# Batched loading of the per-tile expert numbers on the tensor and vector engines, with the vector engine's tile loop unrolled to match

A Trainium2 kernel in raw Bass, reviewed for correctness before it was run.

## The reference

~~~python
import numpy as np
import jax
import jax.numpy as jnp
def _softmax(x, axis=-1):
    return jax.nn.softmax(x, axis=axis)
def _gelu(x):
    return jax.nn.gelu(x, approximate=True)
def _silu(x):
    return jax.nn.silu(x)
def _sigmoid(x):
    return jax.nn.sigmoid(x)
def _layernorm(x, axis=-1, eps=1e-05):
    m = jnp.mean(x, axis=axis, keepdims=True)
    v = jnp.var(x, axis=axis, keepdims=True)
    return (x - m) / jnp.sqrt(v + eps)
def _scatter_add(tgt, idx, src, axis=0):
    return tgt.at[idx].add(src)
def _segment_sum(src, seg, n):
    return jax.ops.segment_sum(src, seg, n)
kernel_name = 'mk_early_fusion_d1_tok_img1024_r4_2feb24'
def setup_inputs(seed: int=0):
    np.random.seed(seed)
    _w = jnp.asarray
    def _rec_inputs():
        import jax
        import jax.numpy as jnp
        _rk = jax.random.key(seed)
        x = -0.00016672 + 0.999947 * jax.random.normal(jax.random.fold_in(_rk, 1), (16, 3, 96, 96), jnp.float32)
        txt = 0.00213415 + 1.41303 * jax.random.normal(jax.random.fold_in(_rk, 2), (16, 77, 256), jnp.float32)
        return (x, txt)
    x, txt = _rec_inputs()
    def _L0_tok_setup():
        import jax, jax.numpy as jnp
        import numpy as np
        EMBED_DIM = 256
        IMAGE_SIZE = 96
        CHANNELS = 3
        PATCH = 16
        NUM_PATCHES = (IMAGE_SIZE // PATCH) ** 2
        PATCH_DIM = PATCH * PATCH * CHANNELS
        def _patchify(x, patch):
            B, C, H, W = x.shape
            hp, wp = (H // patch, W // patch)
            x = x.reshape(B, C, hp, patch, wp, patch)
            x = x.transpose(0, 2, 4, 1, 3, 5)
            return x.reshape(B, hp * wp, C * patch * patch)
        key = jax.random.key(seed)
        k_x, k_w, k_b, k_cls, k_pos = jax.random.split(key, 5)
        x = jax.random.normal(k_x, (64, CHANNELS, IMAGE_SIZE, IMAGE_SIZE), dtype=jnp.float32)
        W = jax.random.normal(k_w, (EMBED_DIM, PATCH_DIM), dtype=jnp.float32) / np.sqrt(PATCH_DIM)
        b = jax.random.normal(k_b, (EMBED_DIM,), dtype=jnp.float32) * 0.01
        cls_token = jax.random.normal(k_cls, (1, 1, EMBED_DIM), dtype=jnp.float32)
        pos_embedding = jax.random.normal(k_pos, (1, 1 + NUM_PATCHES, EMBED_DIM), dtype=jnp.float32)
        return {'x': x, 'W': W, 'b': b, 'cls_token': cls_token, 'pos_embedding': pos_embedding}
    _L0_tok_all = _L0_tok_setup()
    _L0_tok_in = {k: v for k, v in _L0_tok_all.items() if k in ('W', 'b', 'cls_token', 'pos_embedding')}
    del _L0_tok_all
    def _L0_attn_setup():
        import jax, jax.numpy as jnp
        import numpy as np
        B, T, D = (4, 1024, 256)
        EPS = 1e-06
        key = jax.random.key(seed)
        ks = jax.random.split(key, 9)
        s = 0.02
        f32 = jnp.float32
        return {'x_seq': jax.random.normal(ks[0], (B, T, D), f32), 'W_q': jax.random.normal(ks[1], (D, D), f32) * s, 'b_q': jax.random.normal(ks[2], (D,), f32) * s, 'W_k': jax.random.normal(ks[3], (D, D), f32) * s, 'b_k': jax.random.normal(ks[4], (D,), f32) * s, 'W_v': jax.random.normal(ks[5], (D, D), f32) * s, 'b_v': jax.random.normal(ks[6], (D,), f32) * s, 'W_a': jax.random.normal(ks[7], (D, D), f32) * s, 'b_a': jax.random.normal(ks[8], (D,), f32) * s}
    _L0_attn_all = _L0_attn_setup()
    _L0_attn_in = {k: v for k, v in _L0_attn_all.items() if k in ('W_q', 'b_q', 'W_k', 'b_k', 'W_v', 'b_v', 'W_a', 'b_a')}
    del _L0_attn_all
    def _L0_ffn_setup():
        import jax, jax.numpy as jnp
        import numpy as np
        B, T, D, E, K = (2, 512, 256, 8, 2)
        H = 2 * D
        key = jax.random.key(seed)
        ks = jax.random.split(key, 5)
        s = 0.02
        return {'x': jax.random.normal(ks[0], (B, T, D), jnp.float32), 'Wr': jax.random.normal(ks[1], (D, E), jnp.float32) * s, 'br': jnp.zeros((E,), jnp.float32), 'W1': jax.random.normal(ks[2], (E, D, H), jnp.float32) * s, 'b1': jnp.zeros((E, H), jnp.float32), 'W2': jax.random.normal(ks[3], (E, H, D), jnp.float32) * s, 'b2': jnp.zeros((E, D), jnp.float32)}
    _L0_ffn_all = _L0_ffn_setup()
    _L0_ffn_in = {k: v for k, v in _L0_ffn_all.items() if k in ('Wr', 'br', 'W1', 'b1', 'W2', 'b2')}
    del _L0_ffn_all
    return {'x': x, 'txt': txt, 'L0_tok_W': _L0_tok_in['W'], 'L0_tok_b': _L0_tok_in['b'], 'L0_tok_cls_token': _L0_tok_in['cls_token'], 'L0_tok_pos_embedding': _L0_tok_in['pos_embedding'], 'L0_attn_W_q': _L0_attn_in['W_q'], 'L0_attn_b_q': _L0_attn_in['b_q'], 'L0_attn_W_k': _L0_attn_in['W_k'], 'L0_attn_b_k': _L0_attn_in['b_k'], 'L0_attn_W_v': _L0_attn_in['W_v'], 'L0_attn_b_v': _L0_attn_in['b_v'], 'L0_attn_W_a': _L0_attn_in['W_a'], 'L0_attn_b_a': _L0_attn_in['b_a'], 'L0_ffn_Wr': _L0_ffn_in['Wr'], 'L0_ffn_br': _L0_ffn_in['br'], 'L0_ffn_W1': _L0_ffn_in['W1'], 'L0_ffn_b1': _L0_ffn_in['b1'], 'L0_ffn_W2': _L0_ffn_in['W2'], 'L0_ffn_b2': _L0_ffn_in['b2']}
def reference(x, txt, L0_tok_W, L0_tok_b, L0_tok_cls_token, L0_tok_pos_embedding, L0_attn_W_q, L0_attn_b_q, L0_attn_W_k, L0_attn_b_k, L0_attn_W_v, L0_attn_b_v, L0_attn_W_a, L0_attn_b_a, L0_ffn_Wr, L0_ffn_br, L0_ffn_W1, L0_ffn_b1, L0_ffn_W2, L0_ffn_b2):
    import jax
    import jax.numpy as jnp
    def _L0_tok_ref(x, W, b, cls_token, pos_embedding):
        import jax, jax.numpy as jnp
        import numpy as np
        EMBED_DIM = 256
        IMAGE_SIZE = 96
        CHANNELS = 3
        PATCH = 16
        NUM_PATCHES = (IMAGE_SIZE // PATCH) ** 2
        PATCH_DIM = PATCH * PATCH * CHANNELS
        def _patchify(x, patch):
            B, C, H, W = x.shape
            hp, wp = (H // patch, W // patch)
            x = x.reshape(B, C, hp, patch, wp, patch)
            x = x.transpose(0, 2, 4, 1, 3, 5)
            return x.reshape(B, hp * wp, C * patch * patch)
        B = x.shape[0]
        patches = _patchify(x, PATCH)
        tokens = jnp.einsum('bnd,ed->bne', patches, W) + b
        cls = jnp.broadcast_to(cls_token, (B, 1, EMBED_DIM))
        out = jnp.concatenate([cls, tokens], axis=1)
        return out + pos_embedding
    def _L0_attn_ref(x_seq, W_q, b_q, W_k, b_k, W_v, b_v, W_a, b_a):
        import jax, jax.numpy as jnp
        import numpy as np
        B, T, D = (4, 1024, 256)
        EPS = 1e-06
        q = jax.nn.relu(x_seq @ W_q.T + b_q)
        k = jax.nn.relu(x_seq @ W_k.T + b_k)
        v = x_seq @ W_v.T + b_v
        A = jax.nn.sigmoid(x_seq @ W_a.T + b_a)
        log_g = jax.lax.cumsum(jnp.log(A + 1e-06), axis=1, reverse=True)
        wk = k * jnp.exp(log_g)
        scores = jnp.einsum('btd,bsd->bts', q, wk)
        Tn = x_seq.shape[1]
        mask = jnp.tril(jnp.ones((Tn, Tn), bool))
        scores = jnp.where(mask, scores, 0.0)
        num = jnp.einsum('bts,bsd->btd', scores, v)
        denom = scores.sum(-1, keepdims=True) + EPS
        return num / denom
    def _L0_ffn_ref(x, Wr, br, W1, b1, W2, b2):
        import jax, jax.numpy as jnp
        import numpy as np
        B, T, D, E, K = (2, 512, 256, 8, 2)
        H = 2 * D
        logits = jnp.einsum('btd,de->bte', x, Wr) + br
        topv, topi = jax.lax.top_k(logits, K)
        sel_mask = jax.nn.one_hot(topi, E, dtype=logits.dtype).sum(-2) > 0
        neg_inf = jnp.finfo(logits.dtype).min
        gates = jax.nn.softmax(jnp.where(sel_mask, logits, neg_inf), axis=-1)
        h = jax.nn.relu(jnp.einsum('btd,edh->bteh', x, W1) + b1)
        out = jnp.einsum('bte,bteh,ehd->btd', gates, h, W2)
        out = out + jnp.einsum('bte,ed->btd', gates, b2)
        return out
    h = _L0_tok_ref(x, L0_tok_W, L0_tok_b, L0_tok_cls_token, L0_tok_pos_embedding)
    h = jnp.concatenate([h, txt], axis=1)
    h = h + _L0_attn_ref(_layernorm(h, axis=-1), L0_attn_W_q, L0_attn_b_q, L0_attn_W_k, L0_attn_b_k, L0_attn_W_v, L0_attn_b_v, L0_attn_W_a, L0_attn_b_a)
    h = h + _L0_ffn_ref(_layernorm(h, axis=-1), L0_ffn_Wr, L0_ffn_br, L0_ffn_W1, L0_ffn_b1, L0_ffn_W2, L0_ffn_b2)
    return h
_drawn_inputs = setup_inputs
def setup_inputs(seed=0):
    import zlib
    import numpy as np
    out = dict(_drawn_inputs(seed))
    spreads = {'L0_ffn_br': (0.0, 0.1), 'L0_ffn_b1': (0.0, 0.514), 'L0_ffn_b2': (0.0, 0.1)}
    factors = {'L0_tok_b': 8.0,
     'L0_attn_W_q': 8.0,
     'L0_attn_b_q': 64.0,
     'L0_attn_W_k': 7.311,
     'L0_attn_b_k': 187.24,
     'L0_attn_b_v': 8.0,
     'L0_attn_W_a': 8.0,
     'L0_attn_b_a': 24.27}
    for name, (base, spread) in spreads.items():
        noise = np.random.default_rng([zlib.crc32(name.encode()), seed]).standard_normal(out[name].shape)
        drawn = base * np.exp(spread * noise) if base else spread * noise
        out[name] = jnp.asarray(drawn.astype(out[name].dtype))
    for name, factor in factors.items():
        out[name] = (out[name] * factor).astype(out[name].dtype)
    return out
~~~

## The kernel before

This version passed the check below.

Parts that the change does not touch are left out, as marked.

~~~python
from contextlib import ExitStack
import numpy as np
import concourse.bass as bass
from concourse import mybir
F32 = mybir.dt.float32
U32 = mybir.dt.uint32
BF16 = mybir.dt.bfloat16
F32R = mybir.dt.float32r
ALU = mybir.AluOpType
ACT = mybir.ActivationFunctionType
AX = mybir.AxisListType
P = 128
def fusion_block(nc, x, txt, tok_w, tok_b, cls_token, pos, w_q, b_q, w_k, b_k, w_v, b_v, w_a, b_a,
                 w_r, b_r, w_1, b_1, w_2, b_2, out):
    B, C, IMG, _ = x.shape
    _, TXT, D = txt.shape
    PATCH = 16
    SIDE = IMG // PATCH
    NP = SIDE * SIDE
    NI = NP + 1
    T = NI + TXT
    PD = tok_w.shape[1]
    KT = PD // P
    KD = D // P
    E, _, H = w_1.shape
    KH = H // P
    GB = 4
    NG = B // GB
    GT = GB * T
    ROWS = B * SIDE
    W3 = SIDE // 2
    CAP = -(-B * T // P)
    NBLK = E * CAP + 1
    NT = (2 * B * T - E) // P + E
    WCH = KD * H
    EMPTY = 1 << 20
    NX = 4
    UNROLL = 8
    RG = 2
    NR = B // RG
    LN_EPS, A_EPS, DEN_EPS = 1e-5, 1e-6, 1e-6
    with ExitStack() as ctx:
        def sb(name, shape, dt=F32):
            return ctx.enter_context(nc.sbuf_tensor(name, shape, dt))
        def sem(name):
            return ctx.enter_context(nc.semaphore(name))
        bank = [ctx.enter_context(nc.psum_tensor(f"bank{i}", [P, 512], F32)) for i in range(8)]
# ... lines 48 to 74 left out
        block_u = sb("block_u", [NT, 1], U32)
        expert_row = sb("expert_row", [1, NT + UNROLL], U32)
        ids_u = sb("ids_u", [NT, P], U32)
        ids_f = sb("ids_f", [NT, P])
# ... lines 79 to 84 left out
        b2_all = sb("b2_all", [P, E, D])
        gathered = sb("gathered", [P, NX, D])
        bias_cols = sb("bias_cols", [P, 3, KD])
        zeros = sb("zeros", [P, T])
# ... lines 89 to 97 left out
        def size(tensors):
            return sum(mybir.dt.size(dt) * int(np.prod(shape[1:])) for _, shape, dt in tensors)
        def shared(*lists):
            assert all(size(ts) <= size(lists[-1]) for ts in lists), [size(ts) for ts in lists]
            made = []
            for ts in lists[:-1]:
                with ExitStack() as inner:
                    made.append([inner.enter_context(nc.sbuf_tensor(*t)) for t in ts])
            return *made, [ctx.enter_context(nc.sbuf_tensor(*t)) for t in lists[-1]]
# ... lines 107 to 117 left out
        attention_only = [("tokT", [P, KD, B, NI], F32), ("wT", [P, 4, KD, D], F32), ("xT", [P, 2, KD, GT], F32),
                          ("aT", [P, KD, GT], F32), ("gT", [P, KD, GT], F32), ("kT", [P, 2, KD, GT], F32),
                          ("qT", [P, 2, KD, GT], F32), ("v", [T, 2 * GB, D + 1], F32), ("sT", [T, 2, T], F32),
                          ("y2T", [P, 2, KD, T], F32)]
        assert size(attention_only[:2]) <= size(weights) // E and size(attention_only[:5]) >= size(weights) // E
        assert size(attention_only[:6]) >= size(weights) // E * 2 and size(attention_only[:8]) >= size(weights) // E * 3
        (x_rows, x_cols, patches, tok_w_rows, tok_wT, _, tokT, wT, xT, aT, gT, kT, qT, v, sT, y2T), (back,), w_raw, (w_all,) = shared(
            patches_only + [("between", [P, gap_words], F32)] + attention_only,
            [("back", [T, 2, B, D], F32)], [(f"w_raw{e}", [P, 2, 2, WCH], F32) for e in range(E)], weights)
        x_tok = nc.dram_tensor("x_tok", [B * T + P, D], F32).ap()
        slot_ids = nc.dram_tensor("slot_ids", [NBLK * P, 1], U32).ap()
        y_tok = nc.dram_tensor("y_tok", [2 * B * T + NT * P, D], F32).ap()
# ... lines 130 to 132 left out
        iota_ready = sem("iota_ready")
        consts_ready = sem("consts_ready")
        tokw_in = sem("tokw_in")
        x_in = [sem(f"x_in{c}") for c in range(C)]
# ... lines 137 to 208 left out
        hhi_done = sem("hhi_done")
        hlo_done = sem("hlo_done")
        down_mm = sem("down_mm")
        y_done = sem("y_done")
        back_in = [sem(f"back_in{i}") for i in range(NG)]
        mixed = sem("mixed")
        stored = sem("stored")
        TURN, PROJ, SCORE, NUM, TURN2, ROUTER = 2, 6, 10, 11, 13, 14
        SLOTS = B + ROUTER + 2
        EARLY = E
        ORDER = (2, 1, 0)
        late = {B + PROJ + 1: EARLY, B + PROJ + 2: EARLY + 1, B + SCORE + 1: EARLY + 2, B + SCORE + 2: EARLY + 3,
                B + SCORE + 3: EARLY + 4, B + SCORE + 4: EARLY + 5}
        V_BANKS = (4, 2, 3, 4)
        NCH = 2 * E
        def w_part(n, part):
            return w_all[:, n // 2, part, n % 2, :]
        def raw_part(n):
            return w_raw[n // 2][:, 1, n % 2, :]
        NSETUP = 3 + C * 2 * 2 + 4
        block = ctx.enter_context(nc.Block())
        @block.sync
        def _(sp):
            for c in range(C):
                for r in range(SIDE):
                    sp.dma_start(x_rows[r * B:(r + 1) * B, c].rearrange("b y w -> b (y w)"),
                                 x[:, c, r * PATCH:(r + 1) * PATCH, :].rearrange("b y w -> b (y w)")).then_inc(x_in[c], 16)
            sp.dma_start(h[NI:T], txt.rearrange("b t d -> t b d")).then_inc(txt_in, 16)
            sp.wait_ge(zeroed, 2)
            sp.dma_start(x_tok[B * T:B * T + P], zero_rows[:]).then_inc(empty_in, 16)
            sp.dma_start(slot_ids.rearrange("(n p) a -> n (p a)", p=P), empty_ids[:]).then_inc(empty_in, 16)
            sp.dma_start(b1_all[:], b_1.rearrange("(a e) n -> a e n", a=1).to_broadcast([P, E, H])).then_inc(bias_in, 16)
            sp.dma_start(b2_all[:], b_2.rearrange("(a e) n -> a e n", a=1).to_broadcast([P, E, D])).then_inc(bias_in, 16)
            def load_matrix(n):
                m, w = (w_1, w_2)[n % 2], n // 2
                sp.dma_start(raw_part(n).rearrange("p (k n) -> p k n", k=(KD, KH)[n % 2]),
                             m[w].rearrange("(k p) n -> p k n", p=P)).then_inc(raw_in[n], 16)
            sp.wait_ge(tok_mm, 4)
            for n in range(EARLY):
                load_matrix(n)
            for b in range(B):
# ... lines 250 to 277 left out
        def _(pool):
# ... lines 279 to 284 left out
                               pattern=[[1, T]], channel_multiplier=-1).then_inc(causal_ready, 1)
            pool.iota(iota8[:], pattern=[[1, E]], base=0, channel_multiplier=0,
                      allow_small_or_imprecise_dtypes=True).then_inc(iota_ready, 1)
            pool.memset(neg_half[:], -0.5).then_inc(pool_step, 1)
            pool.memset(zero_rows[:], 0.0).then_inc(zeroed, 1)
            pool.iota(empty_ids[:], pattern=[[0, P]], base=EMPTY, channel_multiplier=0).then_inc(zeroed, 1)
            pool.memset(zeros[:], 0.0).then_inc(consts_ready, 1)
            pool.memset(v[:, :, D:D + 1], 1.0).then_inc(consts_ready, 1)
            pool.memset(sT[:], 0.0).then_inc(consts_ready, 1)
            pool.memset(tokT[:, :, :, 0:1], 0.0).then_inc(consts_ready, 1)
            pool.iota(payload[:], pattern=[[T, B], [B * T, 2]], base=0, channel_multiplier=1).then_inc(consts_ready, 1)
            pool.iota(region0[:], pattern=[[CAP * P, E]], base=0, channel_multiplier=0,
                      allow_small_or_imprecise_dtypes=True).then_inc(consts_ready, 1)
            pool.iota(tile_no[:], pattern=[[1, 1]], base=0, channel_multiplier=1,
                      allow_small_or_imprecise_dtypes=True).then_inc(consts_ready, 1)
            pool.iota(steps_of[:], pattern=[[P, CAP]], base=0, channel_multiplier=0,
                      allow_small_or_imprecise_dtypes=True).then_inc(consts_ready, 1)
            pool.iota(spare[:], pattern=[[P, NT]], base=2 * B * T, channel_multiplier=1,
                      allow_small_or_imprecise_dtypes=True).then_inc(consts_ready, 1)
            pool.memset(ones_b[:], 1.0).then_inc(consts_ready, 1)
            pool.memset(before[:], 1.0).then_inc(pool_step, 1)
            pool.wait_ge(pool_step, 2)
            pool.affine_select(out=before[:], in_=before[:], compare_op=ALU.is_gt, fill=0.0, base=0,
                               pattern=[[1, T]], channel_multiplier=-1).then_inc(consts_ready, 1)
            steps = 2
            def low_part(n):
                pool.wait_ge(hi_done, n + 1)
                pool.tensor_tensor(w_part(n, 1), raw_part(n), w_part(n, 0).bitcast(F32), ALU.subtract).then_inc(lo_done, 1)
            def put_ids(g):
                if g == 0:
                    pool.wait_ge(empty_in, 32)
                pool.wait_ge(dest_done, g + 1)
                for b in range(g * RG, (g + 1) * RG):
                    for k in range(2):
                        pool.indirect_dma_start(out=slot_ids, out_offset=bass.IndirectOffsetOnAxis(ap=dest[:, b, k:k + 1], axis=0),
                                                in_=payload[:, b, k:k + 1], in_offset=None).then_inc(ids_put, 16)
            def rstd(b, mv, r, done):
                nonlocal steps
                pool.tensor_scalar(r[:, b:b + 1], mv[:, b, 1:2], LN_EPS, None, ALU.add).then_inc(pool_step, 1)
                steps += 1
                pool.wait_ge(pool_step, steps)
                pool.tensor_tensor(r[:, b:b + 1], r[:, b:b + 1], neg_half[:], ALU.pow).then_inc(done, 1)
            for s in range(SLOTS):
# ... lines 328 to 333 left out
                g, i = (s - PROJ) // GB, (s - PROJ) % GB
                if 0 <= g < NG and i == 1:
                    pool.wait_ge(proj_done, 6 * g + 2)
                    pool.tensor_scalar(aT[:], aT[:], A_EPS, None, ALU.add).then_inc(a_done, 1)
                if 0 <= g < NG and i == 3:
                    pool.wait_ge(proj_done, 6 * g + 4)
                    pool.wait_ge(scan_done, g + 1)
                    pool.tensor_tensor(kT[:, g % 2], kT[:, g % 2], gT[:], ALU.mult).then_inc(wk_done, 1)
                if s >= ROUTER + RG and (s - ROUTER) % RG == 0 and (s - ROUTER) // RG <= NR:
                    put_ids((s - ROUTER) // RG - 1)
                if 4 <= s < 4 + EARLY:
# ... lines 345 to 347 left out
            pool.indirect_dma_start(out=ids_u[:], out_offset=None, in_=slot_ids.rearrange("(n p) a -> n (p a)", p=P),
                                    in_offset=bass.IndirectOffsetOnAxis(ap=block_u[:], axis=0)).then_inc(ids_in, 16)
            def gather(i):
                if i >= 2:
                    pool.wait_ge(got[i % 2], 16 * (i // 2))
                if i >= NX:
                    pool.wait_ge(tx_mm, i - NX + 1)
                pool.indirect_dma_start(out=gathered[:, i % NX, :], out_offset=None, in_=x_tok,
                                        in_offset=bass.IndirectOffsetOnAxis(ap=get_idx[:, i:i + 1], axis=0)).then_inc(got[i % 2], 16)
            pool.wait_ge(idx_done, 1)
            for i in range(2):
                pool.wait_ge(x_tok_put[i], 8 * B)
            pool.wait_ge(empty_in, 32)
            for i in range(NX + 2):
                gather(i)
            for i in range(NT):
                pool.wait_ge(y_done, i + 1)
                pool.indirect_dma_start(out=y_tok, out_offset=bass.IndirectOffsetOnAxis(ap=put_idx[:, i:i + 1], axis=0),
                                        in_=y_rows[:, i % 2], in_offset=None).then_inc(put[i % 2], 16)
                if i + NX + 2 < NT:
                    gather(i + NX + 2)
        def setup_tiles():
            tiles = []
# ... lines 371 to 377 left out
            for i in range(4):
                tiles.append((512, wT[:, i], None))
            return tiles
        def tile_view(n, width, parts):
            v_ = bank[n % 6][:, 0:width]
            if parts:
                return v_.rearrange("p (w r b) -> p w r b", w=parts, b=B)
            return v_.rearrange("p (k n) -> p k n", k=2)
        @block.scalar
        def _(act):
            act.dma_start(tok_w_rows[:], tok_w.rearrange("(m p) d -> p m d", p=P)).then_inc(tokw_in, 16)
            act.dma_start(w_rows[:, 0], w_q.rearrange("(m p) d -> p m d", p=P)).then_inc(w_in, 16)
            act.dma_start(w_rows[:, 1], w_k.rearrange("(m p) d -> p m d", p=P)).then_inc(w_in, 16)
            act.dma_start(w_rows[:, 2], w_a.rearrange("(m p) d -> p m d", p=P)).then_inc(w_in, 16)
            act.dma_start(w_rows[:, 3], w_v.rearrange("(m p) d -> p m d", p=P)).then_inc(w_in, 16)
            act.dma_start(pos_rows[:], pos[0]).then_inc(rows_in, 16)
            act.dma_start(add_rows[1:NI, :], tok_b.rearrange("(a d) -> a d", a=1).to_broadcast([NP, D])).then_inc(rows_in, 16)
            act.dma_start(add_rows[0:1, :], cls_token[0]).then_inc(rows_in, 16)
            with nc.allow_non_contiguous_dma(reason="biases"):
                for i, bias in enumerate((b_q, b_k, b_a)):
                    act.dma_start(bias_cols[:, i, :], bias.rearrange("(m p) -> p m", p=P)).then_inc(small_in, 16)
            act.dma_start(bv_all[:], b_v.rearrange("(a d) -> a d", a=1).to_broadcast([T, D])).then_inc(small_in, 16)
            act.dma_start(br_all[:], b_r.rearrange("(a d) -> a d", a=1).to_broadcast([T, E])).then_inc(small_in, 16)
            act.dma_start(wr[:], w_r.rearrange("(k p) e -> p k e", p=P)).then_inc(small_in, 16)
            for n, (width, dst, parts) in enumerate(setup_tiles()):
                if n % 2 == 0:
                    act.wait_ge(turned, n + 1)
                    nc.scalar.activation(dst, tile_view(n, width, parts), ACT.Copy).then_inc(moved_act, 1)
                if n == 2 + 12:
                    act.wait_ge(consts_ready, 11)
                    for j in range(4):
                        half, m = j // 2, j % 2
                        act.wait_ge(tok_mm, j + 1)
                        nc.scalar.activation(tokT[:, m, half * 8:half * 8 + 8, 1:NI],
                                             bank[6 + j % 2][:, 0:8 * NP].rearrange("p (b n) -> p b n", b=8),
                                             ACT.Copy).then_inc(tok_moved, 1)
            act.wait_ge(small_in, 16 * 6)
            def high_part(n):
                act.wait_ge(raw_in[n], 16)
                nc.scalar.activation(w_part(n, 0), raw_part(n), ACT.Copy).then_inc(hi_done, 1)
            def project(g, w):
                for m in range(KD):
                    j = 2 * ORDER.index(w) + m
                    act.wait_ge(proj_mm, 6 * g + j + 1)
                    dst = (qT[:, g % 2, m], kT[:, g % 2, m], aT[:, m])[w]
                    nc.scalar.activation(dst, bank[2 + m][:, 0:GT], ACT.Sigmoid if w == 2 else ACT.Relu,
                                         bias=bias_cols[:, w, m:m + 1]).then_inc(proj_done, 1)
            for s in range(SLOTS):
                if 0 <= s - TURN < B:
                    b = s - TURN
# ... lines 428 to 434 left out
                g, i = (s - PROJ) // GB, (s - PROJ) % GB
                if 0 <= g < NG and i < 3:
                    if i == 0 and g >= 1:
                        act.wait_ge(scan_done, g)
                    if i == 1 and g >= 2:
                        act.wait_ge(score_mm, GB * (g - 1))
                    project(g, ORDER[i])
# ... lines 442 to 457 left out
            nc.scalar.activation(gate2[:, 1], gap[:], ACT.Sigmoid, scale=-1.0).then_inc(gate_sig, 1)
            def high_x(i, par, first=False):
                act.wait_ge(tx_mm, i + 1)
                if not first:
                    act.wait_ge(up_mm, i - 1)
                nc.scalar.activation(xT_hi[:, par], bank[par][:, 0:D].rearrange("p (k t) -> p k t", k=KD), ACT.Copy).then_inc(xhi_done, 1)
            def high_h(i, par, first=False):
                act.wait_ge(th_mm, i + 1)
                if not first:
                    act.wait_ge(down_mm, i - 1)
                nc.scalar.activation(hT_hi[:, par], bank[4 + par][:, :].rearrange("p (k t) -> p k t", k=KH), ACT.Relu).then_inc(hhi_done, 1)
            high_x(0, 0, True)
            high_x(1, 1, True)
            high_h(0, 0, True)
            high_x(2, 0)
            high_h(1, 1, True)
            high_x(3, 1)
            with act.Fori(2, NT - 2, 2) as i:
                for u in range(2):
                    high_h(i + u, u)
# ... lines 478 to 481 left out
        def _(dve):
# ... lines 483 to 485 left out
                steps[0] += 1
                dve.wait_ge(dve_step, steps[0])
            def low_part(n):
                dve.wait_ge(hi_done, n + 1)
                nc.vector.tensor_tensor(w_part(n, 1), raw_part(n), w_part(n, 0).bitcast(F32), ALU.subtract).then_inc(lo_done, 1)
            dve.wait_ge(rows_in, 48)
            step(nc.vector.tensor_tensor(pos_rows[:], pos_rows[:], add_rows[:], ALU.add))
            dve.wait_ge(causal_ready, 1)
            nc.vector.tensor_copy(causal[:], causal_f[:]).then_inc(dve_step, 1)
            steps[0] += 1
            for c in range(C):
                dve.wait_ge(x_in[c], 16 * SIDE)
                nc.vector.tensor_copy(x_cols[:, c].rearrange("p w y x -> p y w x"),
                                      x_rows[:, c].rearrange("p y (w x) -> p y w x", x=PATCH)).then_inc(x_sorted, 1)
            for n, (width, dst, parts) in enumerate(setup_tiles()):
                if n % 2 == 1:
                    dve.wait_ge(turned, n + 1)
                    nc.vector.tensor_copy(dst, tile_view(n, width, parts)).then_inc(moved_dve, 1)
            dve.wait_ge(small_in, 16 * 6)
            dve.wait_ge(iota_ready, 1)
            dve.wait_ge(consts_ready, 11)
            dve.wait_ge(dve_step, steps[0])
            dve.wait_ge(txt_in, 16)
            def choose(g):
                dve.wait_ge(router_mm, (g + 1) * RG)
                nc.vector.tensor_tensor(logit[:], bank[0][0:T, 256:256 + RG * E].rearrange("t (b e) -> t b e", b=RG),
                                        br_all[:].rearrange("t (a e) -> t a e", a=1).to_broadcast([T, RG, E]), ALU.add).then_inc(logit_done, 1)
                dve.wait_ge(logit_done, g + 1)
                for i in range(RG):
                    ins = nc.vector.max(top8[:, g * RG + i], logit[:, i])
                step(ins)
                for i in range(RG):
                    ins = nc.vector.max_index(idx8[:, i], top8[:, g * RG + i], logit[:, i])
                step(ins)
                step(nc.vector.tensor_copy(idx_f[:], idx8[:, :, 0:2]))
                for k in range(2):
                    ins = nc.vector.tensor_tensor(picked[:, g % 2, k], iota8[:].rearrange("t (a e) -> t a e", a=1).to_broadcast([T, RG, E]),
                                                  idx_f[:, :, k:k + 1].to_broadcast([T, RG, E]), ALU.is_equal)
                step(ins)
                step(nc.vector.tensor_tensor(picked_b[:, g * RG:(g + 1) * RG], picked[:, g % 2, 0], picked[:, g % 2, 1], ALU.add))
                for b in range(g * RG, (g + 1) * RG):
# ... lines 527 to 542 left out
            for s in range(SLOTS):
# ... lines 544 to 587 left out
                g, i = (s - PROJ) // GB, (s - PROJ) % GB
                if 0 <= g < NG and i == 2:
                    dve.wait_ge(a_done, g + 1)
                    if g >= 1:
# ... lines 592 to 598 left out
                    ins.then_inc(scan_done, 1)
                if 0 <= g < NG and i == 3:
                    for b in range(g * GB, (g + 1) * GB):
                        dve.wait_ge(v_mm, b + 1)
                        if g >= 2:
                            dve.wait_ge(num_mm, b - 7)
                        nc.vector.tensor_tensor(v[:, b % (2 * GB), 0:D], bank[V_BANKS[b % GB]][0:T, 0:D], bv_all[:], ALU.add).then_inc(v_done, 1)
                if s >= ROUTER and (s - ROUTER) % RG == RG - 1 and (s - ROUTER) // RG < NR:
                    choose((s - ROUTER) // RG)
                if s >= ROUTER + RG and (s - ROUTER) % RG == 0 and (s - ROUTER) // RG <= NR:
                    place((s - ROUTER) // RG - 1)
                if s - 1 in late:
# ... lines 611 to 623 left out
            dve.wait_ge(expert_mm, 1)
            nc.vector.tensor_scalar(expert_row[:, 1:NT + 1], bank[4][0:1, 0:NT], float(E - 1), None, ALU.min).then_inc(expert_done, 1)
            dve.wait_ge(ids_in, 16)
            nc.vector.tensor_copy(ids_f[:], ids_u[:]).then_inc(ids_f_done, 1)
# ... lines 628 to 638 left out
                dve.wait_ge(x_tok_put[i], 8 * B)
            dve.wait_ge(expert_done, 1)
            def low_x(i, par):
                dve.wait_ge(xhi_done, i + 1)
                nc.vector.tensor_tensor(xT_lo[:, par], bank[par][:, 0:D].rearrange("p (k t) -> p k t", k=KD),
                                        xT_hi[:, par].bitcast(F32), ALU.subtract).then_inc(xlo_done, 1)
            def hidden(i, par, e, first=False):
                dve.wait_ge(up_mm, i + 1)
                if not first:
                    dve.wait_ge(th_mm, i - 1)
                nc.vector.tensor_tensor(h_rows[:, par], bank[2 + par][:, :], b1_all[:, e, :], ALU.add).then_inc(h_done, 1)
            def low_h(i, par):
                dve.wait_ge(hhi_done, i + 1)
                nc.vector.scalar_tensor_tensor(out=hT_lo[:, par], in0=bank[4 + par][:, :].rearrange("p (k t) -> p k t", k=KH), scalar=0.0,
                                               in1=hT_hi[:, par].bitcast(F32), op0=ALU.max, op1=ALU.subtract).then_inc(hlo_done, 1)
            def result(i, par, e, first=False, halves=None):
                dve.wait_ge(down_mm, i + 1)
                if not first:
                    dve.wait_ge(put[par], halves)
                nc.vector.tensor_tensor(y_rows[:, par], bank[6 + par][:, 0:D], b2_all[:, e, :], ALU.add).then_inc(y_done, 1)
            def expert(i):
                return dve.value_load(expert_row[0:1, bass.ds(i + 1, 1)], min_val=0, max_val=E - 1)
            low_x(0, 0)
            hidden(0, 0, expert(0), True)
            low_x(1, 1)
            low_h(0, 0)
            hidden(1, 1, expert(1), True)
            low_x(2, 0)
            low_h(1, 1)
            hidden(2, 0, expert(2))
            low_x(3, 1)
            result(0, 0, expert(0), True)
            low_h(2, 0)
            hidden(3, 1, expert(3))
            low_x(4, 0)
            result(1, 1, expert(1), True)
            with dve.Fori(3, NT - 3, 2) as i:
                for u in range(2):
                    par = (1 + u) % 2
                    low_h(i + u, par)
                    hidden(i + u + 1, 1 - par, expert(i + u + 1))
                    low_x(i + u + 2, par)
                    result(i + u - 1, 1 - par, expert(i + u - 1), halves=(i - 1) * 8)
            for i in range(NT - 3, NT):
                low_h(i, i % 2)
                if i + 1 < NT:
                    hidden(i + 1, (i + 1) % 2, expert(i + 1))
                if i + 2 < NT:
                    low_x(i + 2, i % 2)
                result(i - 1, (i - 1) % 2, expert(i - 1), halves=16 * ((i - 1) // 2))
            result(NT - 1, (NT - 1) % 2, expert(NT - 1), halves=16 * ((NT - 1) // 2))
            dve.wait_ge(gate_sig, 2)
            for g in range(NG):
                dve.wait_ge(back_in[g], 32)
                for k in range(2):
                    for b in range(g * GB, (g + 1) * GB):
                        ins = nc.vector.scalar_tensor_tensor(out=h[:, b, :], in0=back[:, k, b], scalar=gate2[:, k, b:b + 1],
                                                             in1=h[:, b, :], op0=ALU.mult, op1=ALU.add)
                        if k == 1:
                            ins.then_inc(mixed, 1)
                    if k == 0:
                        step(ins)
        @block.tensor
        def _(pe):
            pe.wait_ge(ident_ready, 1)
            def tile_free(n):
                if n >= 6:
                    m = n - 6
                    pe.wait_ge(moved_act if m % 2 == 0 else moved_dve, m // 2 + 1)
            pe.wait_ge(tokw_in, 16)
            n = 0
# ... lines 710 to 754 left out
            for s in range(SLOTS):
# ... lines 756 to 781 left out
                if 0 <= s - NUM < B:
# ... lines 783 to 787 left out
                    if ranked:
                        pe.wait_ge(slot_read, ranked)
                    nc.tensor.matmul(bank[6][0:T, 0:D + 1], sT[:, b % 2], v[:, b % (2 * GB), :], start=True, stop=True).then_inc(num_mm, 1)
                g, i = (s - PROJ) // GB, (s - PROJ) % GB
                if 0 <= g < NG and i < 3:
                    if i == 0:
                        pe.wait_ge(xT_done, GB * (g + 1))
                    for m in range(KD):
                        j = 6 * g + 2 * i + m
                        if j >= 2:
                            pe.wait_ge(proj_done, j - 1)
                        if i == 0 and g:
                            pe.wait_ge(v_done, GB * (g - 1) + 2 + m)
                        for k in range(KD):
                            ins = nc.tensor.matmul(bank[2 + m][:, 0:GT], wT[:, ORDER[i], k, m * P:(m + 1) * P], xT[:, g % 2, k, :],
                                                   start=(k == 0), stop=(k == KD - 1))
                        ins.then_inc(proj_mm, 1)
                if 0 <= g < NG and i == 3:
                    for c in range(GB):
                        if c in (1, 2):
# ... lines 808 to 822 left out
                if 0 <= s - ROUTER < B:
# ... lines 824 to 832 left out
                    ins.then_inc(router_mm, 1)
                if s >= ROUTER + RG and (s - ROUTER) % RG == 0 and (s - ROUTER) // RG <= NR:
                    g = (s - ROUTER) // RG - 1
                    pe.wait_ge(picked_done, g + 1)
                    pe.wait_ge(fin_done, min(B, s - NUM + 1))
                    for n, (ones, of) in enumerate(((before, picked_b), (ones_b, tally))):
                        ins = nc.tensor.matmul(bank[6][0:T, 320:320 + RG * E], ones[:],
                                               of[:, g * RG:(g + 1) * RG, :].rearrange("t b e -> t (b e)"), start=(n == 0), stop=(n == 1))
                    ins.then_inc(rank_mm, 1)
                    ranked = g + 1
            nc.tensor.matmul(bank[5][0:NT, 0:E], ones_b[:, 0:NT], tally[:, B, :], start=True, stop=True).then_inc(count_mm, 1)
            pe.wait_ge(block_done, 1)
            nc.tensor.transpose(bank[4][0:1, 0:NT], of_tile[:, 0:1], ident[0:NT, 0:NT]).then_inc(expert_mm, 1)
            pe.wait_ge(ids_f_done, 1)
            pe.wait_ge(slot_read, NR)
            nc.tensor.transpose(bank[6][:, 0:NT], ids_f[:], ident[0:NT, 0:NT]).then_inc(ids_mm, 1)
            def turn_x(i, par, buf, got_value, first=False):
                pe.wait_ge(got[par], got_value)
                if not first:
                    pe.wait_ge(xlo_done, i - 1)
                for k in range(KD):
                    ins = nc.tensor.transpose(bank[par][:, k * P:(k + 1) * P], gathered[:, buf, k * P:(k + 1) * P], ident[:])
                ins.then_inc(tx_mm, 1)
            PASSES = ((0, 0), (0, 1), (1, 0))
            def expert(i):
                return pe.value_load(expert_row[0:1, bass.ds(i + 1, 1)], min_val=0, max_val=E - 1)
            def up(i, par, e, first=False):
                pe.wait_ge(lo_done, 2 * e + 2)
                pe.wait_ge(xlo_done, i + 1)
                if not first:
                    pe.wait_ge(h_done, i - 1)
                for n, (a, c) in enumerate(PASSES):
                    for k in range(KD):
                        ins = nc.tensor.matmul(bank[2 + par][:, :], (xT_hi, xT_lo)[a][:, par, k, :], w_all[:, e, c, 0, k * H:(k + 1) * H],
                                               start=(n + k == 0), stop=(n == 2 and k == KD - 1))
                ins.then_inc(up_mm, 1)
            def turn_h(i, par, first=False):
                pe.wait_ge(h_done, i + 1)
                if not first:
                    pe.wait_ge(hlo_done, i - 1)
                for k in range(KH):
                    ins = nc.tensor.transpose(bank[4 + par][:, k * P:(k + 1) * P], h_rows[:, par, k * P:(k + 1) * P], ident[:])
                ins.then_inc(th_mm, 1)
            def down(i, par, e, first=False):
                pe.wait_ge(hlo_done, i + 1)
                if not first:
                    pe.wait_ge(y_done, i - 1)
                for n, (a, c) in enumerate(PASSES):
                    for k in range(KH):
                        ins = nc.tensor.matmul(bank[6 + par][:, 0:D], (hT_hi, hT_lo)[a][:, par, k, :], w_all[:, e, c, 1, k * D:(k + 1) * D],
                                               start=(n + k == 0), stop=(n == 2 and k == KH - 1))
                ins.then_inc(down_mm, 1)
            pe.wait_ge(expert_done, 1)
            pe.wait_ge(idx_done, 1)
            turn_x(0, 0, 0, 16, True)
            turn_x(1, 1, 1, 16, True)
            up(0, 0, expert(0), True)
            turn_h(0, 0, True)
            up(1, 1, expert(1), True)
            turn_x(2, 0, 2, 32)
            def tile_step(i, n, e_down, e_up):
                turn_h(i, n % 2)
                up(i + 1, (n + 1) % 2, e_up)
                turn_x(i + 2, n % 2, (n + 2) % NX, (i - n % 2) * 8 + 32)
                down(i - 1, (n + 1) % 2, e_down)
            turn_h(1, 1, True)
            up(2, 0, expert(2))
            turn_x(3, 1, 3, 32)
            down(0, 0, expert(0), True)
            turn_h(2, 0)
            up(3, 1, expert(3))
            turn_x(4, 0, 0, 48)
            down(1, 1, expert(1), True)
            tile_step(3, 3, expert(2), expert(4))
            assert NX < NT - 2 * NX and (NT - 2 * NX - NX) % UNROLL == 0 and UNROLL % NX == 0
            with pe.Fori(NX, NT - 2 * NX, UNROLL) as i:
                _, e_of = nc.values_load_multi_w_load_instructions(expert_row[0:1, bass.ds(i, UNROLL + 2)], engines=[mybir.EngineType.PE],
                                                                   min_val=0, max_val=E - 1)
                for n in range(UNROLL):
                    tile_step(i + n, n, e_of[n], e_of[n + 2])
            for i in range(NT - 2 * NX, NT - 2):
                tile_step(i, i % NX, expert(i - 1), expert(i + 1))
            turn_h(NT - 2, 0)
            up(NT - 1, 1, expert(NT - 1))
            down(NT - 3, 1, expert(NT - 3))
            turn_h(NT - 1, 1)
            down(NT - 2, 0, expert(NT - 2))
            down(NT - 1, 1, expert(NT - 1))
_INS = ['x', 'txt', 'L0_tok_W', 'L0_tok_b', 'L0_tok_cls_token', 'L0_tok_pos_embedding', 'L0_attn_W_q', 'L0_attn_b_q',
        'L0_attn_W_k', 'L0_attn_b_k', 'L0_attn_W_v', 'L0_attn_b_v', 'L0_attn_W_a', 'L0_attn_b_a', 'L0_ffn_Wr', 'L0_ffn_br',
        'L0_ffn_W1', 'L0_ffn_b1', 'L0_ffn_W2', 'L0_ffn_b2']
_OUTS = [((16, 114, 256), 'float32')]
def kernel(**inputs):
    import numpy as _np
    import concourse.bacc as _bacc
    from concourse import mybir as _mybir
    from concourse.bass_utils import run_bass_kernel_spmd as _run
    nc = _bacc.Bacc("TRN2", target_bir_lowering=False, num_devices=1)
    arrays, args = {}, []
    for name in _INS:
        a = _np.ascontiguousarray(inputs[name])
        arrays[f"in_{name}_dram"] = a
        args.append(nc.dram_tensor(f"in_{name}_dram", a.shape, _mybir.dt.from_np(a.dtype), kind="ExternalInput").ap())
    for i, (shape, dtype) in enumerate(_OUTS):
        dt = _mybir.dt.from_np(_np.dtype(dtype))
        args.append(nc.dram_tensor(f"out_{i}_dram", shape, dt, kind="ExternalOutput").ap())
    fusion_block(nc, *args)
    r = _run(nc, [arrays], core_ids=[0])
    return r.results[0]["out_0_dram"]
~~~

## The change

The kernel reads each tile's expert number from `expert_row` into engine registers. The change replaces the single loads on the tensor and vector engines with a helper, `experts_from`, that loads ten consecutive entries at once. The vector engine's mixture-of-experts loop takes the tensor engine's shape: a prologue, an eight-way unrolled `Fori` and an epilogue, each fed by one batch. `expert_row` is cleared at setup so that the batches may reach one entry past either end of the real data.

~~~diff
--- before.py
+++ after.py
@@ -225,8 +225,12 @@
             return w_all[:, n // 2, part, n % 2, :]
         def raw_part(n):
             return w_raw[n // 2][:, 1, n % 2, :]
         NSETUP = 3 + C * 2 * 2 + 4
+        assert NX < NT - 2 * NX and (NT - 3 * NX) % UNROLL == 0 and UNROLL % NX == 0
+        def experts_from(i, engine):
+            return nc.values_load_multi_w_load_instructions(expert_row[0:1, bass.ds(i, UNROLL + 2)], engines=[engine],
+                                                            min_val=0, max_val=E - 1)[1]
         block = ctx.enter_context(nc.Block())
         @block.sync
         def _(sp):
             for c in range(C):
@@ -301,8 +305,9 @@
                       allow_small_or_imprecise_dtypes=True).then_inc(consts_ready, 1)
             pool.iota(spare[:], pattern=[[P, NT]], base=2 * B * T, channel_multiplier=1,
                       allow_small_or_imprecise_dtypes=True).then_inc(consts_ready, 1)
             pool.memset(ones_b[:], 1.0).then_inc(consts_ready, 1)
+            pool.memset(expert_row[:], 0).then_inc(consts_ready, 1)
             pool.memset(before[:], 1.0).then_inc(pool_step, 1)
             pool.wait_ge(pool_step, 2)
             pool.affine_select(out=before[:], in_=before[:], compare_op=ALU.is_gt, fill=0.0, base=0,
                                pattern=[[1, T]], channel_multiplier=-1).then_inc(consts_ready, 1)
@@ -403,9 +408,9 @@
                 if n % 2 == 0:
                     act.wait_ge(turned, n + 1)
                     nc.scalar.activation(dst, tile_view(n, width, parts), ACT.Copy).then_inc(moved_act, 1)
                 if n == 2 + 12:
-                    act.wait_ge(consts_ready, 11)
+                    act.wait_ge(consts_ready, 12)
                     for j in range(4):
                         half, m = j // 2, j % 2
                         act.wait_ge(tok_mm, j + 1)
                         nc.scalar.activation(tokT[:, m, half * 8:half * 8 + 8, 1:NI],
@@ -502,9 +507,9 @@
                     dve.wait_ge(turned, n + 1)
                     nc.vector.tensor_copy(dst, tile_view(n, width, parts)).then_inc(moved_dve, 1)
             dve.wait_ge(small_in, 16 * 6)
             dve.wait_ge(iota_ready, 1)
-            dve.wait_ge(consts_ready, 11)
+            dve.wait_ge(consts_ready, 12)
             dve.wait_ge(dve_step, steps[0])
             dve.wait_ge(txt_in, 16)
             def choose(g):
                 dve.wait_ge(router_mm, (g + 1) * RG)
@@ -655,39 +660,42 @@
                 dve.wait_ge(down_mm, i + 1)
                 if not first:
                     dve.wait_ge(put[par], halves)
                 nc.vector.tensor_tensor(y_rows[:, par], bank[6 + par][:, 0:D], b2_all[:, e, :], ALU.add).then_inc(y_done, 1)
-            def expert(i):
-                return dve.value_load(expert_row[0:1, bass.ds(i + 1, 1)], min_val=0, max_val=E - 1)
+            def tile_step(i, n, e_down, e_up):
+                low_h(i, n % 2)
+                hidden(i + 1, (n + 1) % 2, e_up)
+                low_x(i + 2, n % 2)
+                result(i - 1, (n + 1) % 2, e_down, halves=(i - 1 - (n + 1) % 2) * 8)
+            e_of = experts_from(0, mybir.EngineType.DVE)
             low_x(0, 0)
-            hidden(0, 0, expert(0), True)
+            hidden(0, 0, e_of[1], True)
             low_x(1, 1)
             low_h(0, 0)
-            hidden(1, 1, expert(1), True)
+            hidden(1, 1, e_of[2], True)
             low_x(2, 0)
             low_h(1, 1)
-            hidden(2, 0, expert(2))
+            hidden(2, 0, e_of[3])
             low_x(3, 1)
-            result(0, 0, expert(0), True)
+            result(0, 0, e_of[1], True)
             low_h(2, 0)
-            hidden(3, 1, expert(3))
+            hidden(3, 1, e_of[4])
             low_x(4, 0)
-            result(1, 1, expert(1), True)
-            with dve.Fori(3, NT - 3, 2) as i:
-                for u in range(2):
-                    par = (1 + u) % 2
-                    low_h(i + u, par)
-                    hidden(i + u + 1, 1 - par, expert(i + u + 1))
-                    low_x(i + u + 2, par)
-                    result(i + u - 1, 1 - par, expert(i + u - 1), halves=(i - 1) * 8)
-            for i in range(NT - 3, NT):
-                low_h(i, i % 2)
-                if i + 1 < NT:
-                    hidden(i + 1, (i + 1) % 2, expert(i + 1))
-                if i + 2 < NT:
-                    low_x(i + 2, i % 2)
-                result(i - 1, (i - 1) % 2, expert(i - 1), halves=16 * ((i - 1) // 2))
-            result(NT - 1, (NT - 1) % 2, expert(NT - 1), halves=16 * ((NT - 1) // 2))
+            result(1, 1, e_of[2], True)
+            tile_step(3, 3, e_of[3], e_of[5])
+            with dve.Fori(NX, NT - 2 * NX, UNROLL) as i:
+                e_of = experts_from(i, mybir.EngineType.DVE)
+                for n in range(UNROLL):
+                    tile_step(i + n, n, e_of[n], e_of[n + 2])
+            e_of = experts_from(NT - 2 * NX, mybir.EngineType.DVE)
+            for n in range(2 * NX - 2):
+                tile_step(NT - 2 * NX + n, n, e_of[n], e_of[n + 2])
+            low_h(NT - 2, 0)
+            hidden(NT - 1, 1, e_of[2 * NX])
+            result(NT - 3, 1, e_of[2 * NX - 2], halves=(NT - 4) * 8)
+            low_h(NT - 1, 1)
+            result(NT - 2, 0, e_of[2 * NX - 1], halves=(NT - 2) * 8)
+            result(NT - 1, 1, e_of[2 * NX], halves=(NT - 2) * 8)
             dve.wait_ge(gate_sig, 2)
             for g in range(NG):
                 dve.wait_ge(back_in[g], 32)
                 for k in range(2):
@@ -853,10 +861,8 @@
                 for k in range(KD):
                     ins = nc.tensor.transpose(bank[par][:, k * P:(k + 1) * P], gathered[:, buf, k * P:(k + 1) * P], ident[:])
                 ins.then_inc(tx_mm, 1)
             PASSES = ((0, 0), (0, 1), (1, 0))
-            def expert(i):
-                return pe.value_load(expert_row[0:1, bass.ds(i + 1, 1)], min_val=0, max_val=E - 1)
             def up(i, par, e, first=False):
                 pe.wait_ge(lo_done, 2 * e + 2)
                 pe.wait_ge(xlo_done, i + 1)
                 if not first:
@@ -883,42 +889,42 @@
                                                start=(n + k == 0), stop=(n == 2 and k == KH - 1))
                 ins.then_inc(down_mm, 1)
             pe.wait_ge(expert_done, 1)
             pe.wait_ge(idx_done, 1)
-            turn_x(0, 0, 0, 16, True)
-            turn_x(1, 1, 1, 16, True)
-            up(0, 0, expert(0), True)
-            turn_h(0, 0, True)
-            up(1, 1, expert(1), True)
-            turn_x(2, 0, 2, 32)
             def tile_step(i, n, e_down, e_up):
                 turn_h(i, n % 2)
                 up(i + 1, (n + 1) % 2, e_up)
                 turn_x(i + 2, n % 2, (n + 2) % NX, (i - n % 2) * 8 + 32)
                 down(i - 1, (n + 1) % 2, e_down)
+            e_of = experts_from(0, mybir.EngineType.PE)
+            turn_x(0, 0, 0, 16, True)
+            turn_x(1, 1, 1, 16, True)
+            up(0, 0, e_of[1], True)
+            turn_h(0, 0, True)
+            up(1, 1, e_of[2], True)
+            turn_x(2, 0, 2, 32)
             turn_h(1, 1, True)
-            up(2, 0, expert(2))
+            up(2, 0, e_of[3])
             turn_x(3, 1, 3, 32)
-            down(0, 0, expert(0), True)
+            down(0, 0, e_of[1], True)
             turn_h(2, 0)
-            up(3, 1, expert(3))
+            up(3, 1, e_of[4])
             turn_x(4, 0, 0, 48)
-            down(1, 1, expert(1), True)
-            tile_step(3, 3, expert(2), expert(4))
-            assert NX < NT - 2 * NX and (NT - 2 * NX - NX) % UNROLL == 0 and UNROLL % NX == 0
+            down(1, 1, e_of[2], True)
+            tile_step(3, 3, e_of[3], e_of[5])
             with pe.Fori(NX, NT - 2 * NX, UNROLL) as i:
-                _, e_of = nc.values_load_multi_w_load_instructions(expert_row[0:1, bass.ds(i, UNROLL + 2)], engines=[mybir.EngineType.PE],
-                                                                   min_val=0, max_val=E - 1)
+                e_of = experts_from(i, mybir.EngineType.PE)
                 for n in range(UNROLL):
                     tile_step(i + n, n, e_of[n], e_of[n + 2])
-            for i in range(NT - 2 * NX, NT - 2):
-                tile_step(i, i % NX, expert(i - 1), expert(i + 1))
+            e_of = experts_from(NT - 2 * NX, mybir.EngineType.PE)
+            for n in range(2 * NX - 2):
+                tile_step(NT - 2 * NX + n, n, e_of[n], e_of[n + 2])
             turn_h(NT - 2, 0)
-            up(NT - 1, 1, expert(NT - 1))
-            down(NT - 3, 1, expert(NT - 3))
+            up(NT - 1, 1, e_of[2 * NX])
+            down(NT - 3, 1, e_of[2 * NX - 2])
             turn_h(NT - 1, 1)
-            down(NT - 2, 0, expert(NT - 2))
-            down(NT - 1, 1, expert(NT - 1))
+            down(NT - 2, 0, e_of[2 * NX - 1])
+            down(NT - 1, 1, e_of[2 * NX])
 _INS = ['x', 'txt', 'L0_tok_W', 'L0_tok_b', 'L0_tok_cls_token', 'L0_tok_pos_embedding', 'L0_attn_W_q', 'L0_attn_b_q',
         'L0_attn_W_k', 'L0_attn_b_k', 'L0_attn_W_v', 'L0_attn_b_v', 'L0_attn_W_a', 'L0_attn_b_a', 'L0_ffn_Wr', 'L0_ffn_br',
         'L0_ffn_W1', 'L0_ffn_b1', 'L0_ffn_W2', 'L0_ffn_b2']
 _OUTS = [((16, 114, 256), 'float32')]
~~~

## The check

The check is the build for the chip, then a run in the instruction-level simulator with its race detector on. The run must end, and the outputs must be finite and agree with the reference within bounds. The ways it can end:

A. it passes
B. a data race: two accesses to the same memory (SBUF, PSUM or DRAM) that nothing orders, a PSUM bank conflict among them
C. a semaphore race: a wait that different increments can meet, or an increment or clear that is not ordered with a wait and can change what the wait sees
D. deadlock or hang: instructions wait on each other for ever, whether the build finds the cycle, the simulator stops, or the run times out
E. NaN or inf turns up in an output or on the way
F. wrong values: finite, but they differ from the reference by more than the check allows
G. a read of memory that was never written or still holds another tile's data, or an access out of bounds
H. the build refuses the kernel: no space, an operand or instruction that the hardware rules do not allow, or a check of the builder such as low-precision accumulation
I. the chip stops the program with an error

## The review, before the run

Sizes: T=114, B=16, E=8, NT=(3648-8)//128+8=36, NX=4 and UNROLL=8. The moved assert holds: 4<28, 24%8=0 and 8%4=0. Both `Fori(NX, NT - 2 * NX, UNROLL)` loops run at i=4, 12 and 20.

**Reads of `expert_row`.** The tensor has 44 columns. Batches start at 0, 4, 12, 20 and 28, so they cover columns 0 to 37. The vector engine writes `expert_row[:, 1:NT + 1]`, columns 1 to 36. Columns 0 and 37 are real reads of otherwise unwritten bytes, and `pool.memset(expert_row[:], 0)` covers both. Zero also lies within `min_val=0, max_val=E - 1`.

**Order of memset, write and loads.** The memset increments `consts_ready`. The vector engine waits for 12 long before its write, and that write increments `expert_done`. Both the tensor and the vector engine wait on `expert_done` before their first batch. The edge columns are therefore ordered too, by Pool, `consts_ready`, vector engine and `expert_done`.

**`consts_ready` count.** The increments are zeros, v, sT, tokT, payload, region0, tile_no, steps_of, spare, ones_b, now expert_row, and last the affine_select on `before`. That is 12, and both visible waits became 12. An untouched wait for 11 in the omitted lines would no longer cover `before`. However, the tensor engine's use of `before` follows `picked_done`, which comes from the vector engine after its wait for 12. Nothing new blocks Pool, so the higher count cannot hang.

**Expert mapping.** Entry k of a batch at i belongs to tile i+k-1.
- Prologue: `e_of[1]` to `e_of[5]` are tiles 0 to 4, as used.
- Loop: `e_of[n]` is tile i+n-1 for `result`/`down`, and `e_of[n + 2]` is tile i+n+1 for `hidden`/`up`.
- Epilogue from 28: `e_of[6]`, `e_of[7]` and `e_of[8]` are tiles 33, 34 and 35, matching the final calls.

**Vector engine coverage.**
- `low_x`: 0–4, then 5, 6–29 and 30–35.
- `hidden`: 0–3, then 4, 5–28, 29–34 and 35.
- `low_h`: 0–2, then 3, 4–27, 28–33, 34 and 35.
- `result`: 0–1, then 2, 3–26, 27–32, 33, 34 and 35.

Each occurs 36 times in the old order, so no new wait cycle forms with the scalar engine, the tensor engine or Pool. The start values 4, 12, 20 and 28 are even, so n%2 is the tile's parity. That keeps the choices of `bank[par]`, `bank[4 + par]`, `bank[6 + par]` and `y_rows[:, par]` right.

**Reuse of `y_rows` while a scatter is in flight.** `result(j)` needs j//2 earlier scatters of its parity, which is 16*(j//2). The new `halves=(i - 1 - (n + 1) % 2) * 8` with j=i-1 gives (j-j%2)*8, the same number. Spot values are j=2: 16, j=3: 16, j=4: 32. The final three are 256, 272 and 272 for j=33, 34 and 35. No later scatter of that parity can contribute early, because Pool's scatter waits `y_done`.

**Tensor engine epilogue.** `tile_step(NT - 2 * NX + n, n, ...)` gives the same buffer and the same `got` value as the old `i % NX`, because 28 is a multiple of both 2 and 4. Its `lo_done` wait, `2 * e + 2`, still uses the right tile's expert.

**PSUM and numerics.** Operations, operands, dtypes and accumulation flags are unchanged. The semaphores still separate the tensor engine's writes from the readers, for example `xlo_done` before `turn_x` and `y_done` before `down`.

**Build.** Ten loaded values at once already worked in the tensor engine's loop, whose addresses and waits are at least as numerous as the vector engine's. Ten-wide static batches replace a larger number of single loads on the tensor engine. The vector engine already used register-valued `b1_all[:, e, :]` and `b2_all[:, e, :]`. An integer zero memset of a uint32 tile on Pool is ordinary.

The place that deserves least trust is register pressure on the vector engine. Ten live experts now sit beside many loop-derived wait values. After that comes a possible hidden wait on `consts_ready`.

Chances: A 0.89, B 0.02, C 0.01, D 0.02, E 0.005, F 0.015, G 0.01, H 0.025, I 0.005.

Forecast: A

## The result

The version passed the check.

## An earlier try

An earlier version of this change read memory that it had not written, or went out of bounds:

~~~text
RuntimeError: Attempt to read data for sbuf tensor expert_row (id: 34) accessed memory that's partially uninitialized
~~~

From that version to this one:

~~~diff
--- before.py
+++ after.py
@@ -300,18 +300,19 @@
             pool.iota(region0[:], pattern=[[CAP * P, E]], base=0, channel_multiplier=0,
                       allow_small_or_imprecise_dtypes=True).then_inc(consts_ready, 1)
             pool.iota(tile_no[:], pattern=[[1, 1]], base=0, channel_multiplier=1,
                       allow_small_or_imprecise_dtypes=True).then_inc(consts_ready, 1)
             pool.iota(steps_of[:], pattern=[[P, CAP]], base=0, channel_multiplier=0,
                       allow_small_or_imprecise_dtypes=True).then_inc(consts_ready, 1)
             pool.iota(spare[:], pattern=[[P, NT]], base=2 * B * T, channel_multiplier=1,
                       allow_small_or_imprecise_dtypes=True).then_inc(consts_ready, 1)
             pool.memset(ones_b[:], 1.0).then_inc(consts_ready, 1)
+            pool.memset(expert_row[:], 0).then_inc(consts_ready, 1)
             pool.memset(before[:], 1.0).then_inc(pool_step, 1)
             pool.wait_ge(pool_step, 2)
             pool.affine_select(out=before[:], in_=before[:], compare_op=ALU.is_gt, fill=0.0, base=0,
                                pattern=[[1, T]], channel_multiplier=-1).then_inc(consts_ready, 1)
             steps = 2
             def low_part(n):
                 pool.wait_ge(hi_done, n + 1)
                 pool.tensor_tensor(w_part(n, 1), raw_part(n), w_part(n, 0).bitcast(F32), ALU.subtract).then_inc(lo_done, 1)
             def put_ids(g):
@@ -402,19 +403,19 @@
                     act.dma_start(bias_cols[:, i, :], bias.rearrange("(m p) -> p m", p=P)).then_inc(small_in, 16)
             act.dma_start(bv_all[:], b_v.rearrange("(a d) -> a d", a=1).to_broadcast([T, D])).then_inc(small_in, 16)
             act.dma_start(br_all[:], b_r.rearrange("(a d) -> a d", a=1).to_broadcast([T, E])).then_inc(small_in, 16)
             act.dma_start(wr[:], w_r.rearrange("(k p) e -> p k e", p=P)).then_inc(small_in, 16)
             for n, (width, dst, parts) in enumerate(setup_tiles()):
                 if n % 2 == 0:
                     act.wait_ge(turned, n + 1)
                     nc.scalar.activation(dst, tile_view(n, width, parts), ACT.Copy).then_inc(moved_act, 1)
                 if n == 2 + 12:
-                    act.wait_ge(consts_ready, 11)
+                    act.wait_ge(consts_ready, 12)
                     for j in range(4):
                         half, m = j // 2, j % 2
                         act.wait_ge(tok_mm, j + 1)
                         nc.scalar.activation(tokT[:, m, half * 8:half * 8 + 8, 1:NI],
                                              bank[6 + j % 2][:, 0:8 * NP].rearrange("p (b n) -> p b n", b=8),
                                              ACT.Copy).then_inc(tok_moved, 1)
             act.wait_ge(small_in, 16 * 6)
             def high_part(n):
                 act.wait_ge(raw_in[n], 16)
@@ -501,19 +502,19 @@
                 dve.wait_ge(x_in[c], 16 * SIDE)
                 nc.vector.tensor_copy(x_cols[:, c].rearrange("p w y x -> p y w x"),
                                       x_rows[:, c].rearrange("p y (w x) -> p y w x", x=PATCH)).then_inc(x_sorted, 1)
             for n, (width, dst, parts) in enumerate(setup_tiles()):
                 if n % 2 == 1:
                     dve.wait_ge(turned, n + 1)
                     nc.vector.tensor_copy(dst, tile_view(n, width, parts)).then_inc(moved_dve, 1)
             dve.wait_ge(small_in, 16 * 6)
             dve.wait_ge(iota_ready, 1)
-            dve.wait_ge(consts_ready, 11)
+            dve.wait_ge(consts_ready, 12)
             dve.wait_ge(dve_step, steps[0])
             dve.wait_ge(txt_in, 16)
             def choose(g):
                 dve.wait_ge(router_mm, (g + 1) * RG)
                 nc.vector.tensor_tensor(logit[:], bank[0][0:T, 256:256 + RG * E].rearrange("t (b e) -> t b e", b=RG),
                                         br_all[:].rearrange("t (a e) -> t a e", a=1).to_broadcast([T, RG, E]), ALU.add).then_inc(logit_done, 1)
                 dve.wait_ge(logit_done, g + 1)
                 for i in range(RG):
                     ins = nc.vector.max(top8[:, g * RG + i], logit[:, i])
~~~

## Which parts matter

Each of these was run through the same check:

- the change without its part at lines 305 to 305 (from `pool.memset(before[:], 1.0).then_inc(pool_step, 1)`) of the kernel before: deadlocked ("DeadlockException: Deadlock detected! / simulate(): machine quiescent with 54 timeline(s) still parked — deadlock: /   core 0 I-1068: parked on SemWait { wait: SyncWait { sync_type: semaphore, id: 113, ant_name: Some("turned"), wait_mode: sem_ge_imm, wait_value: Some(16), wait_reg: None }, receive_overhead_ns: 7 }")
- the change without its part at lines 407 to 506 (from `act.wait_ge(consts_ready, 11)`) of the kernel before: passed the check

## Why

The change passed. Its main new risk is the width of the loads. The old single loads and the tensor engine's old loop batches touched only columns 1 to 36 of `expert_row`. With NT=36 the new ten-wide batches start at 0, 4, 12, 20 and 28, so they cover columns 0 to 37.

The vector engine writes `expert_row[:, 1:NT + 1]`, which is columns 1 to 36. Columns 0 and 37 have one writer, `pool.memset(expert_row[:], 0).then_inc(consts_ready, 1)`. Their values are never used: tile j in a batch from i is entry j-i+1, and the prologue never takes `e_of[0]`, nor the epilogue `e_of[9]`. They must still be written, because they are loaded.

The earlier try decides this. It differs by the missing memset and by two waits at 11, and it stopped with "accessed memory that's partially uninitialized" on `expert_row`. The message does not say which column or engine read first.

**Order of memset, write and loads.** Pool's memset is the eleventh increment of `consts_ready`. The vector engine waits on that semaphore, and much later writes the row with `.then_inc(expert_done, 1)`. Both engines run a wait for `expert_done` before their first batch.

**Count.** With the memset there are twelve increments, the last being the `affine_select` on `before`. Leaving out the memset alone leaves eleven against two waits for 12, and that run deadlocked.
- In code order the scalar engine copies tile 14, then waits `consts_ready` for 12, then moves `tokT` and raises `tok_moved`. It waits on Pool, which has only eleven to give.
- The vector engine's setup loop comes before its own `consts_ready` wait. Among the lines shown, the printed wait for `turned` at 16 fits only this loop, at n=15.
- The lines that raise `turned` are left out. That they stand behind `tok_moved` is an inference; the report prints one of 54 parked timelines.

**The raise to 12.** Keeping both waits at 11 with the memset also passed, so this check does not need the raise. Eleven still reaches the memset if Pool's increments arrive in program order, but no longer covers `before`. A likely reason it passed is that the vector engine waits on `a_done`, which Pool raises after that `affine_select`, before the first `choose` leads the tensor engine to use `before`. No run isolates this.

**Reuse of `y_rows`.** For tile j the new `halves=(i - 1 - (n + 1) % 2) * 8` is (j-j%2)*8, equal to 16*(j//2). At most j//2 scatters of that parity can have been issued by then, since scatter j waits for `y_done` at j+1. The wait therefore means all of them have landed. Dropping the parity term would ask 24 of `put[1]` at j=3. Only scatter 1 could have raised it by then, to 16, and scatter 3 waits for result 3: a deadlock (not run). A smaller number would permit overwriting a row still being scattered (not run).

**Parity and index.** Loop bases 4, 12 and 20 and the epilogue base 28 are multiples of 4, so `n % 2` and `(n + 2) % NX` name the right banks and buffers. The moved assert ties NX, NT and UNROLL together. A batch started one column off would pick a neighbouring tile's expert (not run).

The evidence does not settle whether the change is faster, nor how many registers the batches leave free.

## On a chip

No chip run is shown, so speed and behaviour on silicon stay open. The DMA page warns that two transfers in flight on one semaphore can satisfy a wait before the first has landed; by the code, each `put[par]` wait in `result` equals the total of all scatters of that parity that can have been issued by then, so that hazard does not arise there.

## The review in hindsight

The forecast was right. The deciding step was the column count: "Batches start at 0, 4, 12, 20 and 28, so they cover columns 0 to 37", followed by "Columns 0 and 37 are real reads of otherwise unwritten bytes", closed by the memset. The earlier try failed on that tensor without that line. Counting twelve increments against both visible waits also holds, and the run without the memset shows what a count one short does.

One argument was right for this version but not the only one available. The review rested the safety of `before` on the vector engine acting "after its wait for 12". The run with both waits at 11 passed, so the raise was not decisive for this check. The shown code offered a second path, through `a_done`, which Pool raises after the `affine_select`.

The place named as least trusted, register pressure, did no harm: the build accepted the ten-wide batches on the vector engine.

## What to carry to other kernels

When single loads become fixed-width batches, list every column that the batches read and find for each a writer that is ordered before the load; the simulator refuses an unwritten entry even if the loaded value is never used. When a setup instruction joins a counted semaphore, change producer and wait counts together: a wait one above the available increments deadlocked here. A wait one below the new total passed here, which shows only that this check did not need the higher number.
